# A change to a kernel

A Trainium2 kernel in raw Bass. Each change is traced through the code before it is run; then its result is given, and at the end why.

## The inputs

From the reference program:

~~~python
kernel_name = 'mk_adaln_ffn_d2_seqx_r8_c1b74d'
~~~

The reference program's inputs, by name, type and shape:

~~~text
x: float32 [16, 128, 128]
cond_256: float32 [16, 32]
L0_cond_Wqkv: float32 [384, 128]
L0_cond_bqkv: float32 [384]
L0_cond_Wout: float32 [128, 128]
L0_cond_bout: float32 [128]
L0_cond_Wc1: float32 [128, 160]
L0_cond_bc1: float32 [128]
L0_cond_Wc2: float32 [16, 128]
L0_cond_bc2: float32 [16]
L0_cond_We1: float32 [128, 32]
L0_cond_be1: float32 [128]
L0_cond_We2: float32 [128, 128]
L0_cond_be2: float32 [128]
L0_cond_ln_g: float32 [128]
L0_cond_ln_b: float32 [128]
L0_ffn_w_q: float32 [128, 2048]
L0_ffn_bn_gamma: float32 [2048]
L0_ffn_bn_beta: float32 [2048]
L0_ffn_keys: float32 [8, 32, 2, 128]
L0_ffn_down_embed: float32 [1024, 128]
L0_ffn_up_embed: float32 [1024, 128]
L1_cond_rms_w: float32 [128]
L1_cond_wg_W: float32 [128, 8]
L1_cond_wg_b: float32 [8]
L1_cond_gg_W: float32 [32, 8]
L1_cond_gg_b: float32 [8]
L1_cond_W1: float32 [8, 128, 256]
L1_cond_b1: float32 [8, 256]
L1_cond_W2: float32 [8, 256, 256]
L1_cond_b2: float32 [8, 256]
L1_cond_W3: float32 [8, 256, 128]
L1_cond_b3: float32 [8, 128]
L1_ffn_Wg: float32 [128, 8]
L1_ffn_W1: float32 [8, 128, 512]
L1_ffn_b1: float32 [8, 512]
L1_ffn_W2: float32 [8, 512, 128]
L1_ffn_b2: float32 [8, 128]
~~~

## The kernel

This version passes the check below. Parts that the changes do not touch are left out, as marked.

~~~python
from contextlib import ExitStack
import numpy as np
import concourse.bass as bass
from concourse import mybir
F32 = mybir.dt.float32
U32 = mybir.dt.uint32
ALU = mybir.AluOpType
ACT = mybir.ActivationFunctionType
AX_X = mybir.AxisListType.X
P = 128
B = 16
NH, HD = 16, 8
CD = 32
FG = 4
FIELD = 0.3 * 0.7
PH = 8
NK = 32
NE = 8
M1 = 256
FF = 512
# ... lines 21 to 27 stand in the diff
COLS_R = dict(bv=128, bc2=16, be2=128, ln_g=128, ln_b=128, wgb=8, ggb=8)
COLS_8 = dict(b3=128, b2f=128)
def columns(widths):
    at, n = {}, 0
    for name, w in widths.items():
# ... lines 33 to 42 stand in the diff
            "cov", "T0", "T1", "vareps0", "T2", "vareps1", "T3", "vareps2", "vareps3",
            "scale0", "ka0", "scale1", "ka1", "scale2", "ka2", "scale3", "ka3", "weff1", "sim_bias"]
def program(nc, xtok, xT, pA, pL, pC, pR, p8, wq, wqT, down, up, w1, w2, w3, f1, f2, out):
    A_AT, A_N = columns(COLS_A)
    L_AT, L_N = columns(COLS_L)
# ... lines 48 to 51 left out
    with ExitStack() as ctx:
        def sb(name, shape, dt=F32):
            return ctx.enter_context(nc.sbuf_tensor(name, shape, dt))
        def sem(name):
            return ctx.enter_context(nc.semaphore(name))
        x_all = sb("x_all", [P, B, P])
        x1T_all = sb("x1T_all", [P, TOK])
# ... lines 59 to 67 left out
        ident = sb("ident", [P, P])
        weff = sb("weff", [P, 512])
        sim_bias = sb("sim_bias", [P, 512])
        gate_bias = sb("gate_bias", [P, B, NE])
        iota8 = sb("iota8", [P, NE])
        mhalf = sb("mhalf", [P, B])
# ... lines 74 to 79 left out
        def part(n):
            used[0] += n
            assert used[0] <= 2 * RING * 1024
            return flat[:, used[0] - n:used[0]]
        wq_sb = part(2048)
        wqT_sb = part(2048)
# ... lines 86 to 92 stand in the diff
        cpack = part(C_N)
        rows = part(R_N)
        gate_rhs, gate_rows, ones = part(P), part(NE), part(P)
        hidb, fas = part(B), part(B)
        mx4 = part(16)
        tl, ec, cden, zden, rz_att = part(NH), part(NH), part(NH), part(NH), part(NH)
        o_n = part(P)
        v_stage = part(P)
        field_a, field_b, fpT, fa = part(P), part(P), part(B), part(P)
        small = part(32)
        o_sum, x1_sum = part(B), part(B)
# ... lines 104 to 110 stand in the diff
        def C(name):
            lo, hi = C_AT[name]
            return cpack[0:CD, lo:hi]
        def R(name, rows_=P):
            lo, hi = R_AT[name]
            return rows[0:rows_, lo:hi]
        S = [region[:, n, :] for n in range(RING)]
        E = [region[:, RING + n, :] for n in range(RING)]
# ... lines 119 to 124 left out
        dtop = sb("dtop", [P, PH, 8])
        etop = sb("etop", [P, PH, 8])
        zsum = sb("zsum", [P, PH])
        rz = [sb(f"rz{a}", [P, PH]) for a in range(2)]
        W_both = sb("W_both", [P, 2048])
# ... lines 130 to 137 stand in the diff
        x2T = sb("x2T", [P, 2 * P])
        square = sb("square", [P, P])
        ssq = sb("ssq", [P, 2])
        msq = sb("msq", [P, 2])
        rms = sb("rms", [P, 2])
# ... lines 143 to 160 left out
        banks = ctx.enter_context(nc.psum_tensor("banks", [P, 8, 512], F32))
        def bank(n, a=0, b=512):
            return banks[:, n, a:b]
        ld_a, ld_c, ld_r, ld_x0, ld_x, ld_wq, ld_wqT = (
            sem("ld_" + n) for n in ("a", "c", "r", "x0", "x", "wq", "wqT"))
        ld_w, ld_l = sem("ld_w"), sem("ld_l")
# ... lines 167 to 173 stand in the diff
        s_ec, s_cden = sem("s_ec"), sem("s_cden")
        s_S, s_mx, s_D, s_E, s_T, s_ET, s_pv = (sem("att_" + n) for n in ("S", "mx", "D", "E", "T", "ET", "pv"))
        s_zd, s_rz, s_on, s_os, s_ostore = sem("s_zd"), sem("s_rzatt"), sem("s_on"), sem("s_os"), sem("s_ostore")
        s_oTp, s_oT, s_x1p, s_x1 = sem("s_oTp"), sem("s_oT"), sem("s_x1p"), sem("s_x1")
        t_x1s, t_simp, t_simr, t_sim = sem("t_x1s"), sem("t_simp"), sem("t_simr"), sem("t_sim")
        topk = sem("topk")
        t_top, t_ez, t_zs, t_rz = (sem("t_" + n) for n in ("top", "ez", "zs", "rz"))
        t_Hp, t_G = sem("t_Hp"), sem("t_G")
        t_P, t_Tp, t_PT, t_x2p, t_x2, t_xst, t_ssq, t_trp, t_x2T = (
            sem("t_" + n) for n in ("P", "Tp", "PT", "x2p", "x2", "xst", "ssq", "trp", "x2T"))
        h_S, h_E, h_me, h_w = sem("h_S"), sem("h_E"), sem("h_me"), sem("h_w")
        e_h1, e_r1, e_h2, e_r2, e_hf, e_g = (sem("e_" + n) for n in ("h1", "r1", "h2", "r2", "hf", "g"))
        e_y, e_acc = sem("e_y"), sem("e_acc")
        g_msq, g_rms, g_g1p, g_lg, g_exp1, g_g2p, g_exp2 = (
            sem("g_" + n) for n in ("msq", "rms", "g1p", "lg", "exp1", "g2p", "exp2"))
        gate = sem("gate")
        g_cw, g_cwTp, g_cwT, g_bias, g_badd, g_cTp, g_cT = (
            sem("g_" + n) for n in ("cw", "cwTp", "cwT", "bias", "badd", "cTp", "cT"))
        tables = sem("tables")
        g_out = sem("g_out")
        def wait(eng, s, value):
            if not isinstance(value, int) or value > 0:
                eng.wait_ge(s, value)
        def col(ap, i):
            return ap[:, ds(i, 1)] if not isinstance(i, int) else ap[:, i:i + 1]
        def cols(ap, i, n=P):
            return ap[:, ds(i * n, n)] if not isinstance(i, int) else ap[:, i * n:(i + 1) * n]
# ... lines 201 to 206 left out
        def _(sp):
            sp.dma_start(apack, pA).then_inc(ld_a, 16)
            sp.dma_start(cpack[0:CD, :], pC).then_inc(ld_c, 16)
            sp.dma_start(x1T_all[:, 0:4 * P], xT[:, 0:4 * P]).then_inc(ld_x0, 16)
            sp.dma_start(rows, pR.broadcast_to([P, R_N])).then_inc(ld_r, 16)
            sp.dma_start(x1T_all[:, 4 * P:TOK], xT[:, 4 * P:TOK]).then_inc(ld_x, 16)
            sp.dma_start(lpack[:, :], pL).then_inc(ld_l, 16)
            sp.dma_start(ident[:, :], pA[:, A_AT["ident"][0]:A_AT["ident"][1]]).then_inc(ld_l, 16)
            sp.dma_start(epack[:, :], p8).then_inc(ld_l, 16)
            sp.dma_start(wq_sb, wq).then_inc(ld_wq, 16)
            sp.dma_start(wqT_sb, wqT).then_inc(ld_wqT, 16)
# ... lines 218 to 235 left out
            sp.wait_ge(g_out, 32 * NG)
        @block.gpsimd
        def _(pool):
            pool.memset(mhalf[:, :], -0.5).then_inc(pool_setup, 1)
            pool.memset(ones, 1.0).then_inc(pool_setup, 1)
# ... lines 241 to 255 stand in the diff
                pool.wait_ge(s_os, b + 1)
                pool.tensor_copy(cols(o_all, b), o_s).then_inc(s_ostore, 1)
            def stage_x(b):
                wait(pool, s_proj, b)
# ... lines 260 to 297 stand in the diff
                if h == 0:
                    pool.wait_ge(t_simr, t + 1)
                wait(pool, h_me, hs - RING + 1)
                pool.tensor_tensor(
                    S[h].rearrange("p (i j) -> p i j", i=NK),
                    sim[a][:, h, :].unsqueeze(2).broadcast_to([P, NK, NK]),
                    sim[a][:, PH + h, :].unsqueeze(1).broadcast_to([P, NK, NK]),
                    ALU.add).then_inc(h_S, 1)
            def weigh(t, a):
                pool.wait_ge(h_w, 8 * t + 8)
                pool.wait_ge(t_G, t + 1)
                pool.tensor_tensor(W[a], W[a], G[a], ALU.mult).then_inc(t_P, 1)
# ... lines 310 to 312 left out
            for c in range(4):
                pool.wait_ge(dve_norm, NORM_DVE.index(f"vareps{c}") + 1)
                pool.tensor_tensor(rstd[:, 4 * c:4 * c + 4], small[:, 4 * c:4 * c + 4], mhalf[:, 0:4],
                                   ALU.pow).then_inc(pool_norm, 1)
            def turn(g, peer, new, more=True):
# ... lines 318 to 324 left out
                if new:
                    keep_x2(t - 1, 1)
                    pool.wait_ge(g_msq, g)
                    pool.tensor_tensor(rms[:, :], msq[:, :], mhalf[:, 0:2], ALU.pow).then_inc(g_rms, 1)
# ... lines 329 to 348 left out
            turn(NG - 1, True, True, more=False)
            turn(NG, False, True, more=False)
        @block.tensor
        def _(pe):
            def mm(o, l, r, start=True, stop=True):
                return pe.matmul(o, l, r, start=start, stop=stop)
            pe.wait_ge(ld_a, 16)
            pe.wait_ge(ld_c, 16)
            pe.wait_ge(pool_setup, 4)
            mm(bank(7, 0, B), C("wc1c"), C("csT")).then_inc(pe_setup, 1)
            mm(bank(6, 0, B), C("we1T"), C("csT")).then_inc(pe_setup, 1)
# ... lines 360 to 470 stand in the diff
                mm(bank(2 + c), cov, U[:, 512 * c:512 * c + 512]).then_inc(pe_norm, 1)
            def variance(c):
                wait_norm(f"T{c}")
                for k in range(4):
                    m = mm(bank(2 + c, k, k + 1), T[:, P * (4 * c + k):P * (4 * c + k + 1)], ones[:, 0:1])
                m.then_inc(pe_norm, 1)
            def folded_keys(c):
                wait_norm(f"ka{c}")
                for k in range(4 * c, 4 * c + 4):
                    m = mm(bank(2 + c // 2, NK * (k % 8), NK * (k % 8) + NK), wqT_sb[:, P * k:P * k + P],
                           ka[:, NK * k:NK * k + NK])
# ... lines 482 to 484 left out
            mm(bank(7, 0, P), mean_bc, A("ident")).then_inc(pe_norm, 1)
            pe.wait_ge(s_x1, B)
            for t in range(B):
                if t % 4 == 0:
                    wait_norm(f"centred{t // 4}")
                m = mm(bank(6, 0, P), o_c[:, P * t:P * t + P], o_c[:, P * t:P * t + P],
# ... lines 491 to 496 stand in the diff
            cov_U(2)
            variance(1)
            cov_U(3)
            variance(2)
            mm(bank(7), ones, kb, start=True, stop=False)
# ... lines 502 to 507 left out
            mm(bank(7), x1neg, weff[:, :], start=False, stop=True).then_inc(pe_norm, 1)
            def key_scores(t, a):
# ... lines 510 to 512 left out
                mm(bank(6), x1s[a][:, :], weff[:, :]).then_inc(t_simp, 1)
            def expert_inputs(t, a, c):
# ... lines 515 to 517 left out
                mm(bank(c), x1s[a][:, :], downT[:, 512 * c:512 * c + 512]).then_inc(t_Hp, 1)
            def weights_T(t, a):
                pe.wait_ge(t_P, t + 1)
                if a == 1:
                    pe.wait_ge(t_G, min(t + 2, B) if isinstance(t, int) else t + 2)
# ... lines 523 to 526 left out
            def peer_out(t):
                pe.wait_ge(t_PT, t + 1)
                wait(pe, t_x2T, t)
                wait(pe, t_simr, min(t + 3, B) if isinstance(t, int) else t + 3)
# ... lines 531 to 533 left out
            def x2_T(t, a):
                pe.wait_ge(t_x2, t + 1)
                pe.transpose(bank(6, P, 2 * P), x2s[a][:, :], ident[:, :]).then_inc(t_trp, 1)
# ... lines 537 to 604 left out
            def turn(g, peer, new, old, more=True):
                t, G1, G2 = 2 * g, g - 1, g - 2
                for s in range(16):
# ... lines 608 to 659 left out
                    if s == 13 and more:
# ... lines 661 to 664 left out
                    if s == 14 and more:
# ... lines 666 to 670 left out
                turn(g, True, True, True)
            turn(NG - 1, True, True, True, more=False)
            turn(NG, False, True, True, more=False)
            turn(NG + 1, False, False, True, more=False)
        @block.scalar
# ... lines 676 to 699 stand in the diff
                act.activation(oT, bank(6, 144, 272), ACT.Copy, accum_out=col(o_sum, b)).then_inc(s_oT, 1)
            def out_x1(b):
                act.wait_ge(s_x1p, b + 1)
                act.activation(cols(x1T_all, b), bank(6, 144, 272), ACT.Identity, bias=A("bout"),
# ... lines 704 to 747 stand in the diff
                if h == 0:
                    act.wait_ge(t_top, t + 1)
                wait(act, h_w, hs - RING + 1)
                act.activation(E[h], S[h], ACT.Exp, bias=neg_max[a][:, h:h + 1]).then_inc(h_E, 1)
            def first_weights(t, a):
# ... lines 753 to 756 left out
                act.activation(W[a], E[0], ACT.Copy, scale=rz[a][:, 0:1]).then_inc(h_w, 1)
            def exp_top(t):
                act.wait_ge(t_top, t + 1)
                wait(act, t_zs, t)
                act.activation(etop[:, :, :], dtop[:, :, :], ACT.Exp).then_inc(t_ez, 1)
            def expert_inputs(t, a):
                act.wait_ge(t_Hp, 2 * t + 2)
                wait(act, t_P, t - 1)
                act.activation(G[a], banks[:, 0:2, :].rearrange("p c n -> p (c n)"),
                               ACT.Gelu_apprx_tanh).then_inc(t_G, 1)
            def weights_T(t):
                act.wait_ge(t_Tp, t + 1)
                wait(act, t_x2p, t)
                act.activation(PT[:, :], banks[:, 0:2, :].rearrange("p c n -> p (c n)"), ACT.Copy).then_inc(t_PT, 1)
            def load_table(function, n):
                wait(act, tables, n)
                act.activation(unused[:, :], ident[:, 0:1], function).then_inc(tables, 1)
# ... lines 774 to 777 left out
            def x2_T(t, a, Gn):
                act.wait_ge(t_trp, t + 1)
                wait(act, e_h1, 8 * Gn)
                act.activation(x2T[:, P * a:P * a + P], bank(6, P, 2 * P), ACT.Copy).then_inc(t_x2T, 1)
            def hidden2(Gn, e):
                act.wait_ge(e_h2, 8 * Gn + e + 1)
                wait(act, e_y, 16 * Gn + e - 1)
                for n in range(2):
                    m = act.activation(H2[e % 2][:, n, :], bank(3, 256 * n, 256 * n + 256), ACT.Relu,
                                       bias=L("b2", 2 * e + n, 2 * e + n + 1))
                m.then_inc(e_r2, 1)
            def sum_T(Gn):
                act.wait_ge(g_cTp, Gn + 1)
                wait(act, e_hf, 16 * Gn)
                act.activation(cT[:, :], bank(7, 0, 256), ACT.Copy).then_inc(g_cT, 1)
            def gate1_exp(Gn):
                act.wait_ge(g_lg, Gn + 1)
                act.activation(lexp[:, :, :], lg[:, :, :], ACT.Exp).then_inc(g_exp1, 1)
            def gate2_exp(Gn):
                act.wait_ge(g_g2p, Gn + 1)
                act.activation(lexp[:, :, :].rearrange("p a e -> p (a e)"), bank(7, 0, 16), ACT.Exp,
                               scale=-1.0).then_inc(g_exp2, 1)
            def hidden1(Gn, e):
                act.wait_ge(e_h1, 8 * Gn + e + 1)
                wait(act, e_h2, 8 * Gn + e - 1)
                for n in range(2):
                    m = act.activation(H1[e % 2][:, n, :], bank(2, 256 * n, 256 * n + 256), ACT.Relu,
                                       bias=L("b1", 2 * e + n, 2 * e + n + 1))
# ... lines 806 to 817 left out
            act.wait_ge(pe_norm, NORM_PE.index("var3") + 1)
            expert_inputs(0, 0)
            act.wait_ge(pe_norm, NORM_PE.index("weff0") + 1)
            act.activation(weff[:, 0:256], bank(2, 0, 256), ACT.Copy).then_inc(act_norm, 1)
# ... lines 822 to 827 left out
            def turn(g, peer, new, old, more=True):
                t, G1, G2 = 2 * g, g - 1, g - 2
                for s in range(16):
# ... lines 831 to 871 left out
                    if s == 14 and more:
# ... lines 873 to 877 left out
            turn(NG - 1, True, True, True, more=False)
            turn(NG, False, True, True, more=False)
            turn(NG + 1, False, False, True, more=False)
        @block.vector
        def _(v):
            def setup_done(name):
                v.wait_ge(dve_setup, DVE_SETUP.index(name) + 1)
# ... lines 885 to 903 stand in the diff
            v.bn_aggr(small[0:B, 6:8], small[0:B, 0:6]).then_inc(dve_setup, 1)
            setup_done("aggr")
            v.tensor_scalar(small[0:B, 8:9], small[0:B, 7:8], 1e-5, None, ALU.add).then_inc(dve_setup, 1)
            v.wait_ge(pool_setup, 5)
            v.tensor_scalar(field_b[0:B, :], field_a[0:B, :], small[0:B, 6:7], small[0:B, 9:10],
                            ALU.subtract, ALU.mult).then_inc(dve_setup, 1)
            setup_done("f3")
# ... lines 911 to 954 stand in the diff
                v.wait_ge(s_zd, b + 1)
                v.reciprocal(rz_att, zden).then_inc(s_rz, 1)
                v.wait_ge(s_rz, b + 1)
                v.tensor_tensor(o_n.rearrange("p (h d) -> p h d", d=HD), o9[:, :, 0:HD],
                                rz_att.unsqueeze(2).broadcast_to([P, NH, HD]), ALU.mult).then_inc(s_on, 1)
                v.wait_ge(s_on, b + 1)
                v.wait_ge(s_vs, b + 1)
                wait(v, s_oTp, b)
                wait(v, s_ostore, b)
# ... lines 964 to 970 stand in the diff
            attend(B - 1, False)
            def norm_done(name):
                v.wait_ge(dve_norm, NORM_DVE.index(name) + 1)
            v.wait_ge(s_oT, B)
            v.tensor_reduce(small[:, 16:17], o_sum, AX_X, ALU.add).then_inc(dve_norm, 1)
            norm_done("mean_col")
            v.tensor_scalar(mean_bc, ones, small[:, 16:17], 1.0 / TOK, ALU.mult, ALU.mult).then_inc(dve_norm, 1)
            v.wait_ge(s_ostore, B)
            v.wait_ge(pe_norm, NORM_PE.index("mean_row") + 1)
            for c in range(4):
                four = lambda ap: ap[:, 512 * c:512 * c + 512].rearrange("p (t n) -> p t n", t=4)
                v.tensor_tensor(four(o_c), four(o_all), bank(7, 0, P).unsqueeze(1).broadcast_to([P, 4, P]),
                                ALU.subtract).then_inc(dve_norm, 1)
            v.wait_ge(s_x1, B)
            v.tensor_reduce(small[:, 17:18], x1_sum, AX_X, ALU.add).then_inc(dve_norm, 1)
            norm_done("x1mean")
            v.tensor_scalar(x1neg, ones, small[:, 17:18], -1.0 / TOK, ALU.mult, ALU.mult).then_inc(dve_norm, 1)
            k3 = lambda ap: ap.rearrange("p (c k) -> p c k", k=NK)
            v.tensor_tensor(k3(kb), k3(A("keysT")), A("beta").unsqueeze(2).broadcast_to([P, 16, NK]), ALU.mult).then_inc(dve_norm, 1)
            v.wait_ge(ld_l, 48)
            v.tensor_scalar(L("wgr"), L("wgr"), L("rms"), None, ALU.mult).then_inc(dve_norm, 1)
            v.wait_ge(pe_norm, NORM_PE.index("cov") + 1)
            v.tensor_scalar(cov, bank(6, 0, P), 1.0 / TOK, None, ALU.mult).then_inc(dve_norm, 1)
            def products(c):
                v.wait_ge(pe_norm, NORM_PE.index(f"CU{c}") + 1)
                v.tensor_tensor(T[:, 512 * c:512 * c + 512], bank(2 + c), U[:, 512 * c:512 * c + 512],
                                ALU.mult).then_inc(dve_norm, 1)
            def variance(c):
                v.wait_ge(pe_norm, NORM_PE.index(f"var{c}") + 1)
                v.tensor_scalar(small[:, 4 * c:4 * c + 4], bank(2 + c, 0, 4), 1e-5, None, ALU.add).then_inc(dve_norm, 1)
            def scaled_keys(c):
                v.wait_ge(pool_norm, c + 1)
                v.tensor_tensor(scale_a[:, 4 * c:4 * c + 4], rstd[:, 4 * c:4 * c + 4], A("gamma", 4 * c, 4 * c + 4),
                                ALU.mult).then_inc(dve_norm, 1)
                norm_done(f"scale{c}")
                v.tensor_tensor(k3(ka[:, P * c:P * c + P]), k3(A("keysT", P * c, P * c + P)),
                                scale_a[:, 4 * c:4 * c + 4].unsqueeze(2).broadcast_to([P, 4, NK]), ALU.mult).then_inc(dve_norm, 1)
# ... lines 1008 to 1017 left out
            v.wait_ge(pe_norm, NORM_PE.index("weff1") + 1)
            v.tensor_copy(weff[:, 256:512], bank(3, 0, 256)).then_inc(dve_norm, 1)
            v.wait_ge(pe_norm, NORM_PE.index("sim_bias") + 1)
            v.tensor_copy(sim_bias[:, :], bank(7)).then_inc(dve_norm, 1)
            norm_done("sim_bias")
            def key_sums(t, a):
                v.wait_ge(t_simp, t + 1)
                wait(v, h_S, 8 * t - 8)
                v.tensor_tensor(sim[a][:, :, :].rearrange("p c k -> p (c k)"), bank(6), sim_bias[:, :],
                                ALU.add).then_inc(topk, 1)
# ... lines 1028 to 1033 left out
            def pair_sums():
                v.wait_ge(topk, 2)
                v.tensor_tensor(pairs[:, :, :, :],
                                top_keys[:, 0:PH, :].unsqueeze(3).broadcast_to([P, PH, 8, 8]),
                                top_keys[:, PH:16, :].unsqueeze(2).broadcast_to([P, PH, 8, 8]), ALU.add).then_inc(topk, 1)
            def top_pairs(t, a):
# ... lines 1040 to 1046 left out
                v.tensor_scalar(neg_max[a][:, :].unsqueeze(2), top[a][:, :, 0:1], -1.0, None, ALU.mult).then_inc(t_sim, 1)
# ... lines 1048 to 1050 left out
            def top_sums(t, a):
                v.wait_ge(t_ez, t + 1)
                v.tensor_reduce(zsum[:, :], etop[:, :, :], AX_X, ALU.add).then_inc(t_zs, 1)
                v.wait_ge(t_zs, t + 1)
                v.reciprocal(rz[a][:, :], zsum[:, :]).then_inc(t_rz, 1)
            def mask(t, a, h):
                hs = 8 * t + h
                v.wait_ge(h_E, hs + 1)
                v.scalar_tensor_tensor(E[h], S[h], top[a][:, h, 7:8], E[h], ALU.is_ge, ALU.mult).then_inc(h_me, 1)
            def add_weights(t, a, h):
                hs = 8 * t + h
                v.wait_ge(h_me, hs + 1)
                if h == 0:
                    v.wait_ge(t_rz, t + 1)
                    wait(v, t_Tp, t - 1)
                    v.tensor_scalar(W[a], E[h], rz[a][:, 0:1], None, ALU.mult).then_inc(h_w, 1)
                else:
                    v.wait_ge(h_w, hs)
                    v.scalar_tensor_tensor(W[a], E[h], rz[a][:, h:h + 1], W[a], ALU.mult, ALU.add).then_inc(h_w, 1)
            def add_peer(t, a):
# ... lines 1071 to 1074 left out
                v.tensor_tensor(x2s[a][:, :], bank(6, 0, P), tile_of(x_all, t), ALU.add).then_inc(t_x2, 1)
            def mean_square(Gn):
                v.wait_ge(t_ssq, 2 * Gn + 2)
                wait(v, g_rms, Gn)
                v.tensor_scalar(msq[:, :], ssq[:, :], 1.0 / P, 1e-6, ALU.mult, ALU.add).then_inc(g_msq, 1)
# ... lines 1080 to 1087 left out
            def logit_max():
                v.wait_ge(gate, 1)
                v.tensor_reduce(lmax[:, :], lg[:, :, :], AX_X, ALU.max).then_inc(gate, 1)
# ... lines 1091 to 1094 left out
            def exp_sum(Gn):
                v.wait_ge(g_exp1, Gn + 1)
                v.tensor_reduce(lsum[:, :], lexp[:, :, :], AX_X, ALU.add).then_inc(gate, 2)
# ... lines 1098 to 1265 left out
            turn(NG - 1, True, True, True, more=False)
            turn(NG, False, True, True, more=False)
            turn(NG + 1, False, False, True, more=False)
def kernel(**inputs):
    import numpy as _np
# ... lines 1271 to 1273 left out
    i = {k: _np.asarray(v) for k, v in inputs.items()}
    c0, f0, c1, f1 = (lambda n, p=p: i[p + n] for p in ("L0_cond_", "L0_ffn_", "L1_cond_", "L1_ffn_"))
    f32 = _np.float32
    def side(parts, widths):
        return _np.concatenate([_np.reshape(parts[n], (-1, w)) for n, w in widths.items()], axis=1)
    WT = c0("Wqkv").T
    bqkv = c0("bqkv")
    pos = _np.arange(P, dtype=f32)
    inv = _np.power(f32(10000.0), _np.repeat(_np.arange(0, P, 2, dtype=f32) / f32(P), 2))
# ... lines 1283 to 1289 stand in the diff
        keysT=f0("keys").transpose(3, 2, 0, 1)), COLS_A)
    pL = side(dict(
        b1=c1("b1").reshape(16, P).T, b2=c1("b2").reshape(16, P).T, bf=f1("b1").reshape(32, P).T,
        wgr=c1("wg_W"), rms=c1("rms_w"), wgf=f1("Wg")), COLS_L)
    pC = side(dict(wc1c=c0("Wc1")[:, P:].T, csT=i["cond_256"].T, we1T=c0("We1").T, ggW=c1("gg_W")), COLS_C)
    pR = side(dict(bv=bqkv[2 * P:], bc2=c0("bc2"), be2=c0("be2"), ln_g=c0("ln_g"), ln_b=c0("ln_b"),
                   wgb=c1("wg_b"), ggb=c1("gg_b")), COLS_R)
    p8 = side(dict(b3=c1("b3"), b2f=f1("b2")), COLS_8)
    x = i["x"]
    w_q = f0("w_q")
    arrays = dict(
        xtok=x, xT=x.reshape(TOK, P).T, pA=pA, pL=pL, pC=pC, pR=pR, p8=p8, wq=w_q,
        wqT=w_q.reshape(P, 16, P).transpose(2, 1, 0).reshape(P, 16 * P),
# ... lines 1303 to 1306 left out
    for name, a in arrays.items():
        a = _np.ascontiguousarray(a)
        maps[f"in_{name}"] = a
        args.append(nc.dram_tensor(f"in_{name}", a.shape, _mybir.dt.from_np(a.dtype), kind="ExternalInput").ap())
# ... lines 1311 to 1314 left out
~~~

## The check

Each version is built for the chip and then run in the instruction-level simulator with its race detector on. The run must end, and the outputs must be finite and agree with the reference within bounds. A version can fail by a data race, a semaphore race, a deadlock, NaN or inf, wrong values, a read of memory that it has not written, or a refusal by the build. The simulator fills memory that was never written with NaN and refuses most reads of bytes that still belong to an earlier tile. The race detector takes semaphore waits and drains, with what follows from them, as order. Queue order serves between TensorE's matmuls and transposes, except in the row-tile case below; on another engine it does not order a compute instruction's write after an earlier compute instruction's read, whatever the distance. It also counts as data races, when nothing orders them, two engines on one PSUM bank and 32-partition quadrant, reads included; two matmuls from different row tiles of one tiling mode into one bank and quadrant; and two Pool instructions in which different Q7 cores both read or both write the same 16 partitions, the cores being counted from each operand's start partition. A wait on an engine's compute instruction covers its earlier compute instructions. Most reads of SBUF or PSUM bytes last written under another tensor's name are refused, padding included.

## Change 1, to the kernel above

~~~diff
--- before.py
+++ after.py
@@ -21,7 +21,7 @@
 NG = B // 2
 TOK = B * P
 RING = 8
-COLS_A = dict(wqT=128, wkT=128, wvT=128, bq=1, bk=1, head_of=16, woT=128, wo=128, wc1T=128, wc2T=16,
+COLS_A = dict(wqT=128, wkT=128, wvT=128, bq=1, bk=1, head4=4, woT=128, wo=128, wc1T=128, wc2T=16,
               we2T=128, peT=128, ident=128, bout=1, bc1=1, be1=1, gamma=16, beta=16, keysT=512)
 COLS_L = dict(b1=16, b2=16, bf=32, wgr=8, rms=1, wgf=8)
 COLS_C = dict(wc1c=128, csT=16, we1T=128, ggW=8)
@@ -33,10 +33,10 @@
         at[name] = (n, n + w)
         n += w
     return at, n
-PE_SETUP = ["hid_bias", "field1", "gate_bias", "field2", "fpT", "U0", "field_scores", "U1", "faT", "U2", "U3"]
+PE_SETUP = ["hid_bias", "field1", "gate_bias", "field2", "fpT", "field_scores", "faT", "U0", "U1", "U2", "U3"]
 DVE_SETUP = ["consts", "gate_rhs", "hid_bias", "gate_rows", "gate_bias", "f2", "stats", "aggr", "vareps",
              "f3", "f4g", "f4b", "fpT", "field_max", "fa_recip", "fa", "faT"]
-ACT_SETUP = ["field1", "U0", "field_exp", "U1", "U2", "U3"]
+ACT_SETUP = ["field1", "field_exp", "U0", "U1", "U2", "U3"]
 NORM_PE = ["mean_row", "cov", "CU0", "CU1", "var0", "CU2", "var1", "CU3", "var2", "var3", "weff0", "weff1",
            "sim_bias"]
 NORM_DVE = ["mean_col", "mean_bc", "centred0", "centred1", "centred2", "centred3", "x1mean", "x1neg", "kb", "wgr",
@@ -86,7 +86,7 @@
         U = part(2048)
         o_all = part(TOK)
         qT, kT = part(P), part(P)
-        k_heads = part(2048)
+        k_heads, ka, kb = part(512), part(512), part(512)
         apack = part(A_N)
         v_aug = part(NH * 9)
         xTs, thT, o_s, oT = part(P), part(P), part(P), part(P)
@@ -104,7 +104,6 @@
         mean_bc, x1neg = part(P), part(P)
         cov = part(P)
         rstd, scale_a = part(B), part(B)
-        ka, kb = k_heads[:, 0:512], k_heads[:, 512:1024]
         def A(name, a=0, b=None):
             lo, hi = A_AT[name]
             return apack[:, lo + a:hi if b is None else lo + b]
@@ -130,8 +129,8 @@
         G_both = sb("G_both", [P, 2048])
         W = [W_both[:, 1024 * a:1024 * a + 1024] for a in range(2)]
         G = [G_both[:, 1024 * a:1024 * a + 1024] for a in range(2)]
-        D = [W_both[:, 512 * r:512 * r + 512] for r in range(FG)]
-        ET = [G_both[:, 512 * r:512 * r + 512] for r in range(FG)]
+        D = [W_both[:, 1024 * q:1024 * q + 1024] for q in range(2)]
+        ET = [G_both[:, 1024 * q:1024 * q + 1024] for q in range(2)]
         o_c, T = W_both[:, :], G_both[:, :]
         PT = sb("PT", [P, 1024])
         x2s = [sb(f"x2s{a}", [P, P]) for a in range(2)]
@@ -167,7 +166,7 @@
         pe_setup, dve_setup, act_setup, pool_setup = (sem(n + "_setup") for n in ("pe", "dve", "act", "pool"))
         pe_norm, dve_norm, pool_norm, act_norm = (sem(n + "_norm") for n in ("pe", "dve", "pool", "act"))
         s_x = sem("s_x")
-        s_qk, s_proj = sem("s_qk"), sem("s_proj")
+        s_proj = sem("s_proj")
         s_q, s_kh = sem("s_q"), sem("s_kh")
         s_vst, s_v, s_vs = sem("s_vst"), sem("s_v"), sem("s_vs")
         s_tanh, s_coh, s_tl = sem("s_tanh"), sem("s_coh"), sem("s_tl")
@@ -241,15 +240,10 @@
             pool.memset(v_aug, 1.0).then_inc(pool_setup, 1)
             pool.iota(iota8[:, :], [[1, NE]], base=0, channel_multiplier=0,
                       allow_small_or_imprecise_dtypes=True).then_inc(pool_setup, 1)
-            pool.wait_ge(ld_x0, 16)
-            pool.tensor_copy(xTs, cols(x1T_all, 0)).then_inc(s_x, 1)
-            pool.wait_ge(pool_setup, 4)
-            pool.wait_ge(dve_setup, DVE_SETUP.index("vareps") + 1)
-            pool.tensor_tensor(small[0:B, 9:10], small[0:B, 8:9], mhalf[0:B, 0:1], ALU.pow).then_inc(pool_setup, 1)
             heads = lambda ap: ap.rearrange("p (h d) -> p h d", h=NH)
             def values(b):
                 pool.wait_ge(s_vst, b + 1)
-                wait(pool, s_pv, FG * b)
+                wait(pool, s_pv, 2 * b)
                 wait(pool, s_vs, b)
                 pool.tensor_tensor(heads(v_aug)[:, :, 0:HD], heads(v_stage), heads(R("bv")), ALU.add).then_inc(s_v, 1)
             def keep_output(b):
@@ -260,38 +254,41 @@
                 pool.tensor_copy(xTs, cols(x1T_all, b)).then_inc(s_x, 1)
             def head_keys(b):
                 pool.wait_ge(s_q, b + 1)
-                for r in range(FG):
-                    wait(pool, s_S, FG * (b - 1) + r + 1)
-                    pool.tensor_tensor(k_heads[:, 512 * r:512 * r + 512].rearrange("p (g n) -> p g n", g=FG),
-                                       kT.unsqueeze(1).broadcast_to([P, FG, P]),
-                                       A("head_of", FG * r, FG * r + FG).unsqueeze(2).broadcast_to([P, FG, P]),
-                                       ALU.mult).then_inc(s_kh, 1)
+                wait(pool, s_S, FG * b)
+                pool.tensor_tensor(k_heads.rearrange("p (g n) -> p g n", g=FG),
+                                   kT.unsqueeze(1).broadcast_to([P, FG, P]),
+                                   A("head4").unsqueeze(2).broadcast_to([P, FG, P]), ALU.mult).then_inc(s_kh, 1)
             def stage_x1(t, a):
                 wait(pool, t_Hp, 2 * t - 2)
                 pool.tensor_copy(x1s[a][:, :], cols(x1T_all, t)).then_inc(t_x1s, 1)
-            pool.wait_ge(ld_x, 16)
-            pool.wait_ge(ld_r, 16)
+            pool.wait_ge(ld_x0, 16)
+            pool.tensor_copy(xTs, cols(x1T_all, 0)).then_inc(s_x, 1)
             pool.wait_ge(ld_a, 16)
             head_keys(0)
+            stage_x(1)
+            pool.wait_ge(pool_setup, 4)
+            pool.wait_ge(ld_r, 16)
             values(0)
-            stage_x(1)
+            pool.wait_ge(dve_setup, DVE_SETUP.index("vareps") + 1)
+            pool.tensor_tensor(small[0:B, 9:10], small[0:B, 8:9], mhalf[0:B, 0:1], ALU.pow).then_inc(pool_setup, 1)
             head_keys(1)
             stage_x(2)
-            def attend(b, more):
+            pool.wait_ge(ld_x, 16)
+            def attend(b, more, stage_more):
+                if more:
+                    head_keys(b + 2)
+                if stage_more:
+                    stage_x(b + 3)
                 values(b + 1)
-                head_keys(b + 2)
                 keep_output(b)
-                if more:
-                    stage_x(b + 3)
-            attend(0, True)
+            attend(0, True, True)
             with pool.Fori(1, B - 3) as b:
-                attend(b, True)
-            attend(B - 3, False)
+                attend(b, True, True)
+            attend(B - 3, True, False)
             pool.wait_ge(s_x1, 2)
             stage_x1(0, 0)
             stage_x1(1, 1)
-            values(B - 1)
-            keep_output(B - 2)
+            attend(B - 2, False, False)
             keep_output(B - 1)
             def pair_scores(t, a, h):
                 hs = 8 * t + h
@@ -360,111 +357,99 @@
             pe.wait_ge(dve_setup, DVE_SETUP.index("gate_rhs") + 1)
             mm(bank(5, 0, P), ones[0:CD, :], gate_rhs[0:CD, :]).then_inc(pe_setup, 1)
             pe.wait_ge(act_setup, 1)
-            mm(banks[0:B, 1, 0:P], thT[:, 0:B], A("we2T")).then_inc(pe_setup, 1)
+            mm(banks[0:B, 6, 0:P], thT[:, 0:B], A("we2T")).then_inc(pe_setup, 1)
             def project(b):
                 pe.wait_ge(s_x, b + 1)
-                wait(pe, s_q, b)
-                mm(bank(0, 0, P), A("wqT"), xTs)
-                mm(bank(0, P, 2 * P), A("wkT"), xTs).then_inc(s_qk, 1)
                 wait(pe, s_tanh, b)
-                mm(bank(7, 0, P), xTs, A("wvT"))
-                mm(bank(7, P, 2 * P), A("wc1T"), xTs).then_inc(s_proj, 1)
+                mm(bank(7, 0, P), A("wqT"), xTs)
+                mm(bank(7, P, 2 * P), A("wkT"), xTs)
+                mm(bank(7, 2 * P, 3 * P), xTs, A("wvT"))
+                mm(bank(7, 3 * P, 4 * P), xTs, A("wc1T")).then_inc(s_proj, 1)
             def coherence(b):
                 pe.wait_ge(s_tanh, b + 1)
                 wait(pe, s_tl, b)
-                mm(bank(1, 0, NH), thT, A("wc2T")).then_inc(s_coh, 1)
-            def scores(b, r):
+                mm(bank(6, 272, 272 + NH), thT, A("wc2T")).then_inc(s_coh, 1)
+            def scores(b):
                 pe.wait_ge(s_q, b + 1)
-                pe.wait_ge(s_kh, FG * b + r + 1)
-                wait(pe, s_ET, FG * (b - 1) + r + 1)
-                mm(bank(2 + r), qT, k_heads[:, 512 * r:512 * r + 512]).then_inc(s_S, 1)
-            def transposes(b, r):
-                pe.wait_ge(s_E, FG * b + r + 1)
-                for g in range(FG):
-                    m = pe.transpose(banks[:, 2 + r, P * g:P * g + P], D[r][:, P * g:P * g + P], A("ident"))
+                pe.wait_ge(s_kh, b + 1)
+                wait(pe, s_D, 2 * b)
+                for r in range(FG):
+                    mm(bank(2 + r), qT[CD * r:CD * r + CD, :], k_heads[CD * r:CD * r + CD, :]).then_inc(s_S, 1)
+            def transposes(b, q):
+                pe.wait_ge(s_E, 2 * b + q + 1)
+                wait(pe, s_ET, 2 * b + q)
+                for g in range(8):
+                    m = pe.transpose(bank(g // FG, P * (g % FG), P * (g % FG) + P), D[q][:, P * g:P * g + P], A("ident"))
                 m.then_inc(s_T, 1)
-            def values(b, r):
-                pe.wait_ge(s_ET, FG * b + r + 1)
-                for g in range(FG):
-                    h = FG * r + g
-                    m = mm(bank(6, 9 * h, 9 * h + 9), ET[r][:, P * g:P * g + P], v_aug[:, 9 * h:9 * h + 9])
+            def values(b, q):
+                pe.wait_ge(s_ET, 2 * b + q + 1)
+                for g in range(8):
+                    h = 8 * q + g
+                    m = mm(bank(6, 9 * h, 9 * h + 9), ET[q][:, P * g:P * g + P], v_aug[:, 9 * h:9 * h + 9])
                 m.then_inc(s_pv, 1)
             def out_T(b):
                 pe.wait_ge(s_os, b + 1)
+                pe.wait_ge(s_tl, min(b + 2, B) if isinstance(b, int) else b + 2)
                 pe.transpose(bank(6, 144, 272), o_s, A("ident")).then_inc(s_oTp, 1)
             def out_proj(b):
                 pe.wait_ge(s_oT, b + 1)
                 mm(bank(6, 144, 272), A("woT"), oT).then_inc(s_x1p, 1)
-            def out_query(c, to):
-                mm(bank(to), A("wo"), wq_sb[:, 512 * c:512 * c + 512]).then_inc(pe_setup, 1)
+            def out_query(c):
+                if c == 0:
+                    pe.wait_ge(ld_wq, 16)
+                    pe.wait_ge(s_D, 2 * B)
+                mm(bank(2 + c), A("wo"), wq_sb[:, 512 * c:512 * c + 512]).then_inc(pe_setup, 1)
             def first_inputs(c):
                 if c == 0:
                     pe.wait_ge(ld_w, 16 * 8)
                     pe.wait_ge(ld_l, 48)
                     pe.wait_ge(t_x1s, 1)
-                    pe.wait_ge(s_q, B)
-                else:
-                    pe.wait_ge(s_tl, B)
+                    pe.wait_ge(s_ET, 2 * B)
                 mm(bank(c), x1s[0][:, :], downT[:, 512 * c:512 * c + 512]).then_inc(t_Hp, 1)
             def attend(b, more, project_more, first=False):
                 transposes(b, 0)
-                transposes(b, 1)
-                if not more:
-                    first_inputs(0)
+                if more:
+                    scores(b + 1)
                 if not first:
                     out_T(b - 1)
-                transposes(b, 2)
-                if first:
-                    pe.wait_ge(s_tl, 1)
-                    out_query(2, 1)
-                transposes(b, 3)
-                if first:
-                    pe.wait_ge(s_q, 2)
-                    out_query(3, 0)
-                else:
+                transposes(b, 1)
+                if not first:
                     out_proj(b - 1)
-                if more:
-                    scores(b + 1, 0)
-                else:
-                    first_inputs(1)
+                if project_more:
+                    project(b + 2)
                 pe.wait_ge(s_v, b + 1)
                 wait(pe, s_x1, b)
                 mm(bank(6, 384, 512), ones, v_aug.rearrange("p (h d) -> p h d", d=9)[:, :, 0:HD]).then_inc(s_vs, 1)
-                for r in range(FG):
-                    values(b, r)
-                    if more and r < FG - 1:
-                        scores(b + 1, r + 1)
-                if first:
-                    pe.wait_ge(act_setup, len(ACT_SETUP))
+                values(b, 0)
                 if more:
                     coherence(b + 1)
-                if project_more:
-                    project(b + 2)
+                values(b, 1)
             pe.wait_ge(dve_setup, DVE_SETUP.index("hid_bias") + 1)
             project(0)
+            pe.wait_ge(dve_setup, DVE_SETUP.index("gate_bias") + 1)
+            scores(0)
+            project(1)
             pe.wait_ge(dve_setup, DVE_SETUP.index("f4b") + 1)
-            pe.transpose(bank(1, 0, B), field_b[0:B, :], A("ident")[0:B, 0:B]).then_inc(pe_setup, 1)
-            pe.wait_ge(ld_wq, 16)
-            out_query(0, 2)
+            pe.transpose(bank(6, 0, B), field_b[0:B, :], A("ident")[0:B, 0:B]).then_inc(pe_setup, 1)
             pe.wait_ge(dve_setup, DVE_SETUP.index("fpT") + 1)
             mm(banks[0:B, 6, 0:P], fpT, A("peT")).then_inc(pe_setup, 1)
-            out_query(1, 3)
             pe.wait_ge(dve_setup, DVE_SETUP.index("fa") + 1)
-            pe.transpose(bank(1, 0, B), fa[0:B, :], A("ident")[0:B, 0:B]).then_inc(pe_setup, 1)
-            for r in range(FG):
-                if r < 2:
-                    pe.wait_ge(act_setup, ACT_SETUP.index(f"U{r}") + 1)
-                scores(0, r)
-            pe.wait_ge(dve_setup, len(DVE_SETUP))
+            pe.transpose(bank(6, 0, B), fa[0:B, :], A("ident")[0:B, 0:B]).then_inc(pe_setup, 1)
+            pe.wait_ge(dve_setup, DVE_SETUP.index("faT") + 1)
             coherence(0)
-            project(1)
             attend(0, True, True, first=True)
             with pe.Fori(1, B - 2) as b:
                 attend(b, True, True)
             attend(B - 2, True, False)
             attend(B - 1, False, False)
+            out_query(0)
+            out_query(1)
             out_T(B - 1)
             out_proj(B - 1)
+            out_query(2)
+            out_query(3)
+            first_inputs(0)
+            first_inputs(1)
             def wait_norm(name):
                 pe.wait_ge(dve_norm, NORM_DVE.index(name) + 1)
             def cov_U(c):
@@ -491,6 +476,7 @@
                        start=(t == 0), stop=(t == B - 1))
             m.then_inc(pe_norm, 1)
             wait_norm("cov")
+            pe.wait_ge(act_setup, len(ACT_SETUP))
             cov_U(0)
             cov_U(1)
             variance(0)
@@ -676,24 +662,24 @@
         def _(act):
             act.wait_ge(pe_setup, 2)
             act.activation(thT[:, 0:B], bank(6, 0, B), ACT.Relu, bias=A("be1")).then_inc(act_setup, 1)
-            def projected(b):
-                act.wait_ge(s_qk, b + 1)
+            def queries_keys(b):
+                act.wait_ge(s_proj, b + 1)
                 wait(act, s_S, FG * b)
-                act.activation(qT, bank(0, 0, P), ACT.Identity, bias=A("bq"))
-                wait(act, s_kh, FG * b)
-                act.activation(kT, bank(0, P, 2 * P), ACT.Identity, bias=A("bk")).then_inc(s_q, 1)
-                act.wait_ge(s_proj, b + 1)
+                act.activation(qT, bank(7, 0, P), ACT.Identity, bias=A("bq"))
+                wait(act, s_kh, b)
+                act.activation(kT, bank(7, P, 2 * P), ACT.Identity, bias=A("bk")).then_inc(s_q, 1)
+            def values_context(b):
                 wait(act, s_v, b)
-                act.activation(v_stage, bank(7, 0, P), ACT.Copy).then_inc(s_vst, 1)
+                act.activation(v_stage, bank(7, 2 * P, 3 * P), ACT.Copy).then_inc(s_vst, 1)
                 wait(act, s_coh, b)
-                act.activation(thT, bank(7, P, 2 * P), ACT.Tanh, bias=col(hidb, b)).then_inc(s_tanh, 1)
-            def exps(b, r):
-                act.wait_ge(s_D, FG * b + r + 1)
-                act.activation(D[r], D[r], ACT.Exp, scale=float(HD) ** -0.5).then_inc(s_E, 1)
-            def probs_T(b, r):
-                act.wait_ge(s_T, FG * b + r + 1)
-                wait(act, s_pv, FG * (b - 1) + r + 1)
-                act.activation(ET[r], bank(2 + r), ACT.Copy).then_inc(s_ET, 1)
+                act.activation(thT, bank(7, 3 * P, 4 * P), ACT.Tanh, bias=col(hidb, b)).then_inc(s_tanh, 1)
+            def exps(b, q):
+                act.wait_ge(s_D, 2 * b + q + 1)
+                act.activation(D[q], D[q], ACT.Exp, scale=float(HD) ** -0.5).then_inc(s_E, 1)
+            def probs_T(b, q):
+                act.wait_ge(s_T, 2 * b + q + 1)
+                wait(act, s_pv, 2 * (b - 1) + q + 1)
+                act.activation(ET[q], banks[:, 0:2, :].rearrange("p c n -> p (c n)"), ACT.Copy).then_inc(s_ET, 1)
             def out_T(b):
                 act.wait_ge(s_oTp, b + 1)
                 wait(act, s_x1p, b)
@@ -704,44 +690,46 @@
                                accum_out=col(x1_sum, b)).then_inc(s_x1, 1)
             def out_query(c):
                 act.wait_ge(pe_setup, PE_SETUP.index(f"U{c}") + 1)
-                act.activation(U[:, 512 * c:512 * c + 512], bank((2, 3, 1, 0)[c]), ACT.Copy).then_inc(act_setup, 1)
+                act.activation(U[:, 512 * c:512 * c + 512], bank(2 + c), ACT.Copy).then_inc(act_setup, 1)
             def attend(b, more, project_more, first=False):
                 probs_T(b, 0)
+                if not first:
+                    out_T(b - 1)
                 probs_T(b, 1)
                 if not first:
-                    out_T(b - 1)
-                probs_T(b, 2)
-                probs_T(b, 3)
-                if first:
-                    out_query(2)
-                    out_query(3)
-                else:
                     out_x1(b - 1)
                 act.wait_ge(s_tl, b + 1)
                 wait(act, s_cden, b)
                 act.activation(ec, tl, ACT.Exp, scale=-1.0).then_inc(s_ec, 1)
+                if project_more:
+                    queries_keys(b + 2)
                 if more:
-                    for r in range(FG):
-                        exps(b + 1, r)
+                    exps(b + 1, 0)
+                    exps(b + 1, 1)
                 if project_more:
-                    projected(b + 2)
+                    values_context(b + 2)
+            act.wait_ge(dve_setup, DVE_SETUP.index("hid_bias") + 1)
             act.wait_ge(pe_setup, PE_SETUP.index("field2") + 1)
-            projected(0)
-            out_query(0)
+            queries_keys(0)
+            values_context(0)
+            queries_keys(1)
             act.wait_ge(dve_setup, DVE_SETUP.index("field_max") + 1)
             act.activation(field_a[0:B, :], banks[0:B, 6, 0:P], ACT.Exp, bias=small[0:B, 10:11],
                            accum_out=small[0:B, 11:12]).then_inc(act_setup, 1)
-            out_query(1)
-            for r in range(FG):
-                exps(0, r)
-            projected(1)
+            exps(0, 0)
+            exps(0, 1)
+            values_context(1)
             attend(0, True, True, first=True)
             with act.Fori(1, B - 2) as b:
                 attend(b, True, True)
             attend(B - 2, True, False)
             attend(B - 1, False, False)
+            out_query(0)
             out_T(B - 1)
+            out_query(1)
             out_x1(B - 1)
+            out_query(2)
+            out_query(3)
             def exp_pairs(t, a, h):
                 hs = 8 * t + h
                 act.wait_ge(h_S, hs + 1)
@@ -885,19 +873,19 @@
             v.memset(small, 0.0).then_inc(dve_setup, 1)
             v.wait_ge(ld_a, 16)
             v.wait_ge(ld_c, 16)
-            v.wait_ge(ld_r, 16)
             cs = C("csT").unsqueeze(2).broadcast_to([CD, B, NE])
             gg = C("ggW").unsqueeze(1).broadcast_to([CD, B, NE])
             v.tensor_tensor(gate_rhs[0:CD, :].rearrange("p (b o) -> p b o", b=B), cs, gg, ALU.mult).then_inc(dve_setup, 1)
             v.wait_ge(pe_setup, 1)
             v.tensor_scalar(hidb, bank(7, 0, B), A("bc1"), None, ALU.add).then_inc(dve_setup, 1)
+            v.wait_ge(ld_r, 16)
             v.tensor_tensor(gate_rows, R("wgb"), R("ggb"), ALU.add).then_inc(dve_setup, 1)
             setup_done("gate_rows")
             v.wait_ge(pe_setup, PE_SETUP.index("gate_bias") + 1)
             v.tensor_tensor(gate_bias[:, :, :], bank(5, 0, P).rearrange("p (b o) -> p b o", b=B),
                             gate_rows.unsqueeze(1).broadcast_to([P, B, NE]), ALU.add).then_inc(dve_setup, 1)
             v.wait_ge(pe_setup, PE_SETUP.index("field2") + 1)
-            v.tensor_tensor(field_a[0:B, :], banks[0:B, 1, 0:P], R("be2", B), ALU.add).then_inc(dve_setup, 1)
+            v.tensor_tensor(field_a[0:B, :], banks[0:B, 6, 0:P], R("be2", B), ALU.add).then_inc(dve_setup, 1)
             setup_done("f2")
             v.bn_stats(small[0:B, 0:6], field_a[0:B, :]).then_inc(dve_setup, 1)
             setup_done("stats")
@@ -911,44 +899,46 @@
             v.tensor_tensor(field_a[0:B, :], field_b[0:B, :], R("ln_g", B), ALU.mult).then_inc(dve_setup, 1)
             setup_done("f4g")
             v.tensor_tensor(field_b[0:B, :], field_a[0:B, :], R("ln_b", B), ALU.add).then_inc(dve_setup, 1)
-            v.wait_ge(pe_setup, PE_SETUP.index("fpT") + 1)
-            v.tensor_copy(fpT, bank(1, 0, B)).then_inc(dve_setup, 1)
-            v.wait_ge(pe_setup, PE_SETUP.index("field_scores") + 1)
-            v.tensor_reduce(small[0:B, 10:11], banks[0:B, 6, 0:P], AX_X, ALU.max, negate=True).then_inc(dve_setup, 1)
-            v.wait_ge(act_setup, ACT_SETUP.index("field_exp") + 1)
-            v.reciprocal(small[0:B, 12:13], small[0:B, 11:12]).then_inc(dve_setup, 1)
-            setup_done("fa_recip")
-            v.tensor_scalar(fa[0:B, :], field_a[0:B, :], small[0:B, 12:13], FIELD, ALU.mult, ALU.mult).then_inc(dve_setup, 1)
-            v.wait_ge(pe_setup, PE_SETUP.index("faT") + 1)
-            v.tensor_copy(fas, bank(1, 0, B)).then_inc(dve_setup, 1)
-            quarter = lambda ap: ap.rearrange("p (g n) -> p g n", g=FG)
-            def row_max(b, r):
-                v.wait_ge(s_S, FG * b + r + 1)
-                v.tensor_reduce(mx4[:, FG * r:FG * r + FG], quarter(bank(2 + r)), AX_X, ALU.max).then_inc(s_mx, 1)
-            def minus_max(b, r):
-                v.wait_ge(s_mx, FG * b + r + 1)
-                wait(v, s_T, FG * (b - 1) + r + 1)
-                v.tensor_tensor(quarter(D[r]), quarter(bank(2 + r)),
-                                mx4[:, FG * r:FG * r + FG].unsqueeze(2).broadcast_to([P, FG, P]),
+            groups = lambda ap: ap.rearrange("p (g n) -> p g n", g=8)
+            def row_max(b, q):
+                v.wait_ge(s_S, FG * b + FG)
+                v.tensor_reduce(mx4[:, 8 * q:8 * q + 8],
+                                groups(banks[:, 2 + 2 * q:4 + 2 * q, :].rearrange("p c n -> p (c n)")),
+                                AX_X, ALU.max).then_inc(s_mx, 1)
+            def minus_max(b, q):
+                v.wait_ge(s_mx, 2 * b + q + 1)
+                wait(v, s_T, 2 * (b - 1) + q + 1)
+                v.tensor_tensor(groups(D[q]), groups(banks[:, 2 + 2 * q:4 + 2 * q, :].rearrange("p c n -> p (c n)")),
+                                mx4[:, 8 * q:8 * q + 8].unsqueeze(2).broadcast_to([P, 8, P]),
                                 ALU.subtract).then_inc(s_D, 1)
             def shifted_scores(b):
                 row_max(b, 0)
                 row_max(b, 1)
                 minus_max(b, 0)
-                row_max(b, 2)
                 minus_max(b, 1)
-                row_max(b, 3)
-                minus_max(b, 2)
-                minus_max(b, 3)
+            row_max(0, 0)
+            v.wait_ge(pe_setup, PE_SETUP.index("fpT") + 1)
+            v.tensor_copy(fpT, bank(6, 0, B)).then_inc(dve_setup, 1)
+            minus_max(0, 0)
+            v.wait_ge(pe_setup, PE_SETUP.index("field_scores") + 1)
+            v.tensor_reduce(small[0:B, 10:11], banks[0:B, 6, 0:P], AX_X, ALU.max, negate=True).then_inc(dve_setup, 1)
+            row_max(0, 1)
+            v.wait_ge(act_setup, ACT_SETUP.index("field_exp") + 1)
+            v.reciprocal(small[0:B, 12:13], small[0:B, 11:12]).then_inc(dve_setup, 1)
+            setup_done("fa_recip")
+            v.tensor_scalar(fa[0:B, :], field_a[0:B, :], small[0:B, 12:13], FIELD, ALU.mult, ALU.mult).then_inc(dve_setup, 1)
+            minus_max(0, 1)
+            v.wait_ge(pe_setup, PE_SETUP.index("faT") + 1)
+            v.tensor_copy(fas, bank(6, 0, B)).then_inc(dve_setup, 1)
             def attend(b, more):
                 v.wait_ge(s_coh, b + 1)
                 wait(v, s_ec, b)
-                v.tensor_tensor(tl, bank(1, 0, NH), R("bc2"), ALU.add).then_inc(s_tl, 1)
+                v.tensor_tensor(tl, bank(6, 272, 272 + NH), R("bc2"), ALU.add).then_inc(s_tl, 1)
                 if more:
                     shifted_scores(b + 1)
                 v.wait_ge(s_ec, b + 1)
                 v.tensor_scalar(cden, ec, 1e-8 / (1 - FIELD), (1 + 1e-8) / (1 - FIELD), ALU.mult, ALU.add).then_inc(s_cden, 1)
-                v.wait_ge(s_pv, FG * b + FG)
+                v.wait_ge(s_pv, 2 * b + 2)
                 v.wait_ge(s_cden, b + 1)
                 o9 = bank(6, 0, 144).rearrange("p (h d) -> p h d", d=9)
                 v.tensor_tensor(zden.unsqueeze(2), o9[:, :, HD:HD + 1], cden.unsqueeze(2), ALU.mult).then_inc(s_zd, 1)
@@ -964,7 +954,6 @@
                 v.scalar_tensor_tensor(o_s, bank(6, 384, 512), col(fas, b), o_n, ALU.mult, ALU.add).then_inc(s_os, 1)
             v.wait_ge(pool_setup, 5)
             setup_done("faT")
-            shifted_scores(0)
             attend(0, True)
             with v.Fori(1, B - 1) as b:
                 attend(b, True)
@@ -1283,7 +1272,7 @@
     pe = _np.sin(pos[:, None] / inv[None, :]).astype(f32)
     pA = side(dict(
         wqT=WT[:, 0:P], wkT=WT[:, P:2 * P], wvT=WT[:, 2 * P:], bq=bqkv[0:P], bk=bqkv[P:2 * P],
-        head_of=_np.repeat(_np.eye(NH, dtype=f32), HD, axis=0),
+        head4=_np.tile(_np.repeat(_np.eye(FG, dtype=f32), HD, axis=0), (FG, 1)),
         woT=c0("Wout").T, wo=c0("Wout"), wc1T=c0("Wc1")[:, :P].T, wc2T=c0("Wc2").T, we2T=c0("We2").T,
         peT=pe.T, ident=_np.eye(P, dtype=f32), bout=c0("bout"), bc1=c0("bc1"), be1=c0("be1"),
         gamma=f0("bn_gamma").reshape(16, P).T, beta=f0("bn_beta").reshape(16, P).T,
~~~

### Trace

1. Hunks in order.
- `COLS_A`: `head_of=16` becomes `head4=4`.
- `PE_SETUP`, `ACT_SETUP`: the `U` entries move to the end.
- `k_heads` shrinks to 512 columns; `ka` and `kb` get parts of their own.
- `D`, `ET`: two halves of 1024 columns.
- `s_qk` is dropped.
- Pool: setup reordered; `values` waits `s_pv` 2b; `head_keys` is one instruction per batch.
- PE: `field2`, `fpT`, `faT` and `coherence` move to bank 6; `project` writes all of bank 7, the `wc1T` matmul with `xTs` first; `scores` is four 32-row matmuls into banks 2 to 5; transposes go to banks 0 and 1; `out_query` and `first_inputs` move to the end.
- PE norm: a wait on `act_setup` before `cov_U(0)`.
- ACT: `projected` is split; reads of bank 7 and banks 0:2.
- DVE: the `ld_r` wait moves; `row_max` and `minus_max` cover two banks; bank 6 reads.
- Host: `head4`.

2. Scores layout. `head4[p, g]` is 1 where (p mod 32)//8 = g, shape [128, 4]. Row tile r contracts channels 32r..32r+31, so bank 2+r, group g is head 4r+g. `D[q]` covers banks 2+2q and 3+2q, so group g is head 8q+g, equal to `h = 8 * q + g` in `values`. Each row tile has its own bank, and both operands start at partition 32r, which is what the Trainium skill, "TensorE: Matmul & The Clock Gate", requires of a tile position. Whether the builder accepts these slices as written is not shown in the printed lines.

3. Operand order in `project`. Before: `mm(bank(7, P, 2 * P), A("wc1T"), xTs)`. After: `mm(bank(7, 3 * P, 4 * P), xTs, A("wc1T"))`. The same skill page gives the product as the first operand transposed times the second. `xTs` is [channel, token] and `wc1T` is [channel, hidden]. The old output was [hidden, token]; the new one is [token, hidden]. Both are 128×128, so no shape check objects. Did the readers change to match? ACT applies `bias=col(hidb, b)` per partition, and `hidb` comes from `mm(bank(7, 0, B), C("wc1c"), C("csT"))`, which is [hidden, batch]: the bias now lands on token partitions. `coherence` runs `mm(bank(6, 272, 272 + NH), thT, A("wc2T"))`, which contracts the partitions of `thT`, now tokens, against the hidden rows of `wc2T`. The host line for `wc1T` is unchanged. So `tl` is wrong for every batch, finite through Tanh. It feeds `ec`, `cden`, `zden`, `rz_att` and `o_n`. The dependence is weak: `cden = ec * 1e-8/(1-FIELD) + (1+1e-8)/(1-FIELD)`. With `ec = exp(-tl)` of moderate size, `cden` moves by about 1e-8 relative, below fp32 resolution. The transposition is a real fault whose effect on the output vanishes unless `tl` falls to about -12 or lower. `tl` is bounded by the weights of `Wc2` and by `bc2`, which are not shown.

4. Bank 7. `project(b)` waits `s_tanh` b, the last ACT read of batch b-1; that wait covers the earlier `qT`, `kT` and `v_stage` reads. `project(0)` waits `hid_bias`, DVE's read of bank 7. ACT reads only after `s_proj` b+1. `values_context(b+2)` follows `queries_keys(b+2)` on the same queue, behind that wait. `mean_row` waits a DVE norm step reached after `s_oT` 16, past every ACT read.

5. Bank 6 in setup. `field2` waits `act_setup` 1, the Relu read. The `fpT` transpose waits `f4b`, after `f2`. `field_scores` waits `fpT`. ACT's exp waits `field_max`. The `faT` transpose waits `fa`, which follows `field_exp`. `coherence(0)` waits `faT`. The chain is closed at each link. `values_context(0)` overwrites `thT` after the wait on `field2`, and reads `hidb` after `hid_bias`.

6. Bank 6 in the loop. PE order in trip b: `out_T(b-1)`, `out_proj(b-1)`, value sum, `values(b,0)`, `coherence(b+1)`, `values(b,1)`.
- `out_T(b-1)` waits `s_os` b and `s_tl` b+1, so DVE's reads of batch b-1 and `tl(b)` are done. The last call waits min(17,16) = 16.
- ACT's `out_T` precedes `out_proj` by `s_oT`; `out_x1(b-1)` precedes the value sum by `s_x1` b.
- `tl(b+1)` waits `s_coh` b+2, but `values(b,1)` is issued after `coherence(b+1)`. DVE reaches `tl(b+1)` only after `attend(b)` passed `s_pv` 2b+2, which closes it.
- DVE `zden(b)` against PE: the next write is `out_T(b)`, behind `s_os` b+1.
- DVE `tl(b+1)` against ACT `out_T(b)`: ordered through PE's `s_tl` b+2 wait.
- Trip 0: `tl(0)` reads after `coherence(0)`. PE's value sum has no `out_T` in front, and `wait(pe, s_x1, 0)` is skipped. `transposes(0,1)` waits `s_E` 2, then `s_D` 2, which is `minus_max(0,1)`, before `tl(0)`. `scores(1)` waits `s_D` 2 as well. `project(2)` waits `s_x` 3 and `s_tanh` 2.

7. Following trip 0 further. `s_tanh` 2 is `values_context(1)`: it waits `s_v` 1 and `s_coh` 1, with ACT's earlier waits `s_D` 2, `s_S` 4, `s_kh` 1. None follows `tl(0)`. `s_x` 3 is `stage_x(2)`, waiting `s_proj` 2, after `head_keys(1)`, which waits `s_q` 2 and `s_S` 4. The pow step waits `vareps` only. `s_ET` 1 is `probs_T(0,0)`, waiting `s_T` 1; ACT's `s_tl` 1 wait comes later in `attend`. `s_v` 1 is Pool's early `values(0)`. So `mm(bank(6, 384, 512), ones, ...)` in trip 0, and `values(0,0)` after it, have no wait that follows DVE's `v.tensor_tensor(tl, bank(6, 272, 272 + NH), ...)`. In the other direction, `tl(0)` waits only `s_coh` 1, `pool_setup` 5 and `faT`. The removed block `if first: pe.wait_ge(s_tl, 1)` held such a wait, when `tl` read bank 1. The first `s_tl` wait now is in `coherence(1)`, after both writes. The columns differ, but the Trainium skill, "PSUM — Partial Sum Buffer", states that two engines on one bank and quadrant collide even on disjoint columns, and both accesses span 128 partitions. The pair is unordered on every schedule.

8. Progress up to that point. Pool: `head_keys(0)` needs `s_q` 1, `stage_x(1)` needs `s_proj` 1, `values(0)` needs `s_vst` 1; ACT supplies them without `f4b`. DVE's `f3` needs `pool_setup` 5, reached after `values(0)`. PE `project(1)` needs `s_tanh` 1 and `s_x` 2, both available. `row_max(0,0)` needs `s_S` 4 from `scores(0)`, which waits `gate_bias` for bank 5. No cycle forms.

9. Remaining places. Banks 2 to 5: `scores(b)` waits `s_D` 2b, `out_query(0)` waits 32. Banks 0 and 1: `transposes` waits `s_ET` 2b+q. `D[q]` waits `s_T`, `ET[q]` waits `s_pv`. The `part` total shrinks: `k_heads`, `ka` and `kb` take 1536 columns against 2048.

10. Weighing. The swapped operands of step 3 would show only at the end. The bank 6 pair of step 7 is met in batch 0 and no printed wait orders it. The forecast is a data race between DVE's read for `tl(0)` and PE's value-sum write into bank 6.

Verdict before the run: it fails with a data race (chance of passing: 6 in 100).

### Result

The version failed with a data race.

~~~text
PsumBankConflict: PSUM bank conflict (core 0): PE WRITE(banks) and the earlier DVE READ(banks) both use PSUM bank 6, partitions 0-31, and nothing orders them: the earlier instruction is DVE instruction #22 and engine PE is only synchronized with DVE instructions through #21.
Prior Instruction I-3446 : DVE TensorTensor wait:S[s_coh]>=1 out=[dt.float32@region_set+13497:[[16384, 128], [1, 16]]] in=[dt.float32@banks_set+3344:[[4096, 128], [1, 16]], dt.float32@region_set+12769:[[16384, 128], [1, 16]]] op=AluOpType.add  update:S[s_tl]++1
Current Instruction I-502 :  PE Matmult wait:S[s_v]>=1 out=[dt.float32@banks_set+3456:[[4096, 128], [1, 128]]] in=[dt.float32@region_set+11705:[[16384, 128], [9, 16], [1, 8]], dt.float32@region_set+13321:[[16384, 128], [1, 128]]] start_tensor_calc=True stop_tensor_calc=True tile_size=(128, 128) tile_position=(0, 0)  update:S[s_vs]++1
~~~

## Trying a fix

Step 7 found it: `I-502` is trip 0's value sum with `s_v` 1; `I-3446`, DVE #22, is `tl(0)` with `s_coh` 1, while PE knows DVE through #21. PE needs `s_tl` 1 first. Step 3's `wc1T` operand swap is mended too.

~~~diff
--- before.py
+++ after.py
@@ -365,5 +365,5 @@
                 mm(bank(7, P, 2 * P), A("wkT"), xTs)
                 mm(bank(7, 2 * P, 3 * P), xTs, A("wvT"))
-                mm(bank(7, 3 * P, 4 * P), xTs, A("wc1T")).then_inc(s_proj, 1)
+                mm(bank(7, 3 * P, 4 * P), A("wc1T"), xTs).then_inc(s_proj, 1)
             def coherence(b):
                 pe.wait_ge(s_tanh, b + 1)
@@ -418,4 +418,6 @@
                 if project_more:
                     project(b + 2)
+                if first:
+                    pe.wait_ge(s_tl, 1)
                 pe.wait_ge(s_v, b + 1)
                 wait(pe, s_x1, b)
~~~

The wait puts trip 0's value sum, and `values(0, 0)` behind it, after DVE's read; later trips have `out_T`'s `s_tl` wait. `tl(0)` needs `coherence(0)`, `faT` and `pool_setup` 5, none of which waits for the value sum, so no cycle forms. The restored operand order matches `hidb` and `wc2T`. The remaining risk is a later race or a wrong value that the early stop hid, perhaps in left-out lines; a pass is likely. Chance of passing: 85 in 100.

The patched version passed the check.

The run confirms that the patched version passes the check; it was not run on a chip. The `if first:` wait cures the race and gives up only the freedom of trip 0's value sum, and of `values(0, 0)` behind it, to start before `tl(0)` has read bank 6. Trips from 1 on gain no wait. The operand order was restored in the same run, so neither hunk was tested alone, and the effect of the swap on the output is not proven.

## Why change 1 failed

The rule is from the Trainium skill, "PSUM — Partial Sum Buffer": two engines may not use one bank and quadrant unordered, even on disjoint columns. Before the change `tl` read bank 1, so the value sum in bank 6 could not meet it.

A chip would be exposed as well: by that page an overlap in time raises `PSUM_COLLISION` and can corrupt the read. Whether the two overlap on a chip is not run.

The trace in hindsight. Step 7 decided it, after step 6 had isolated trip 0.

Step 3's limit of about -12 is wrong for fp32: with `tl` near -2 the `ec` term of `cden` already reaches fp32 resolution, and at -12 it moves `cden` by about 1.6e-3 relative. Step 4's claim on what `mean_row` waits for rested on left-out lines. Step 8 says that ACT supplies all three semaphores, but `s_proj` 1 comes from PE's `project(0)`, which does not wait for `f4b` either, so its conclusion stands. Step 2's doubt is settled: the builder accepted the 32-row slices, since the version reached the simulator. The patched version also restores the `wc1T` operand order that step 3 questioned. The estimate that the swap barely moves the output is not run, since no run had the swap without the race.

To carry over. When a change moves a PSUM read or write into a bank that another engine also reads or writes, check it against each access of that engine to the same bank and 32-partition quadrant, whatever the columns. Trace the peeled first trip separately, because a skipped call such as `out_T(b - 1)` takes its waits with it.
